# A change to a kernel

A Trainium2 kernel in Tile. Each change is traced through the code before it is run; then its result is given, and at the end why.

## The kernel

This version passes the check below. Parts that the changes do not touch are left out, as marked.

~~~python
from contextlib import ExitStack
import concourse.bass as bass
import concourse.tile as tile
from concourse import mybir, bass_isa
from concourse.masks import make_identity
from concourse._compat import with_exitstack
FP = mybir.dt.float32
BF = mybir.dt.bfloat16
I32 = mybir.dt.int32
AF = mybir.ActivationFunctionType
ALU = mybir.AluOpType
AX = mybir.AxisListType
DVE = mybir.EngineType.DVE
SP = mybir.EngineType.SP
PSUM = bass.MemoryType.PSUM
DRAM = bass.MemoryType.DRAM
P = 128
D = 128
H = 8
HD = 16
NT = 8
CH = NT * P
# ... lines 23 to 28 stand in the diff
KW = WN + KE
DB = D + H
PITCH = D + 4
VK = H * (HD + 1)
KV = 2 * D
# ... lines 34 to 37 left out
def kernel_body(ctx: ExitStack, tc: tile.TileContext, x, src, dst, eat, w, out):
    nc = tc.nc
    N = x.shape[0]
    EW = src.shape[1]
    NCH = EW // NT
    E = EW * P
    NW = -(-N // P)
    FULL = N // P
    TAIL = N - FULL * P
# ... lines 47 to 52 stand in the diff
    make_identity(nc, ident)
    iota_i = const.tile([P, P], I32, name="iota_i")
    nc.gpsimd.iota(iota_i, pattern=[[1, P]], base=0, channel_multiplier=0)
    iota_pi = const.tile([P, 1], I32, name="iota_pi")
    nc.gpsimd.iota(iota_pi, pattern=[[1, 1]], base=0, channel_multiplier=1)
    iota_j = const.tile([P, P], FP, name="iota_j")
    iota_p = const.tile([P, 1], FP, name="iota_p")
    eps_t = const.tile([P, 1], FP, name="eps_t")
    nc.vector.memset(eps_t, EPS)
    nc.vector.tensor_copy(iota_j, iota_i)
    nc.vector.tensor_copy(iota_p, iota_pi)
# ... lines 64 to 70 stand in the diff
    def centre(pool, t, n):
        mean = pool.tile([P, 2 * H], FP, name="mean")
        np_ = t.shape[0]
        nc.vector.tensor_reduce(mean[:np_, :n], t.rearrange("p (g c) -> p g c", c=HD), AX.X, ALU.add)
        nc.vector.scalar_tensor_tensor(
            t.rearrange("p (g c) -> p g c", c=HD), mean[:np_, :n, None].to_broadcast([np_, n, HD]),
            -1.0 / HD, t.rearrange("p (g c) -> p g c", c=HD), ALU.mult, ALU.add)
    rows = {}
    def load_row(queue, name):
        v = w[name]
        rows[name] = const.tile([P, D], FP, name=f"r_{name}")
        queue.dma_start(
            out=rows[name], in_=bass.AP(tensor=v.tensor, offset=v.offset, ap=[[0, P], [1, D]]))
    def attribute_rows(pool, i):
        t = pool.tile([5, D], FP, name="wcb")
        nc.sync.dma_start(out=t[0:4, :], in_=w[f"c{i}_w1"][2 * D:2 * D + 4, :])
        nc.sync.dma_start(out=t[4:5, :], in_=w[f"c{i}_b1"][None, :])
# ... lines 88 to 103 stand in the diff
    wc_d = {i: dram.tile([KE, D], FP, name=f"wc_d{i}") for i in (1, 2)}
    web_d = dram.tile([KE, DB], FP, name="web_d")
    dwl_d = dram.tile([P, EW], FP, name="dwl_d")
    dmod_d = dram.tile([P, EW], FP, name="dmod_d")
    rel_d = dram.tile([EW, P], FP, name="rel_d")
    nbs_d = dram.tile([EW, P], BF, name="nbs_d")
    nbe_d = dram.tile([EW, P], BF, name="nbe_d")
    dm0 = const.tile([P, EW], BF, name="dm0")
    ef = const.tile([P, EW], BF, name="ef")
    mask = const.tile([P, 2, NCH], FP, name="mask")
    nm2 = const.tile([P, 2, NCH], FP, name="nm2")
    lo_i = const.tile([P, NCH], I32, name="lo_i")
    w0_i = const.tile([P, NCH], I32, name="w0_i")
# ... lines 117 to 166 stand in the diff
        for i in range(-(-m // P)):
            n = min(P, m - i * P)
            nc.tensor.transpose(ps[:n, i, :], t[:, k + i * P:k + i * P + n], ident)
        if full:
            nc.scalar.activation(sb[:, :full, :], ps[:, :full, :], AF.Copy, scale=scale)
            queue.dma_start(
                out=d_[k:k + full * P, :].rearrange("(i q) p -> q i p", q=P), in_=sb[:, :full, :])
# ... lines 174 to 183 stand in the diff
            tc.tile_pool(name="ps_o", bufs=4, space=PSUM) as pso:
        A = h0
        if TAIL:
            nc.vector.memset(A[:, FULL, :], 0.0)
        d_i = pp.tile([P, EW], I32, name="d_i")
        prev_i = pp.tile([P, EW], I32, name="prev_i")
        step = 8
# ... lines 191 to 233 left out
            tp = pst.tile([P, 4, P], FP, name="tp")
# ... lines 235 to 249 left out
        tmp = pp.tile([P, EW], FP, name="tmp")
# ... lines 251 to 259 left out
        for a, (m, tT) in keep.items():
# ... lines 261 to 280 left out
            to_rows(rel, rel_d, 1.0, pst.tile([P, 4, P], FP, name="tp"), rp.tile([P, 4, P], FP, name="sb"), k, nc.scalar)
# ... lines 282 to 294 left out
        nc.vector.tensor_scalar(dm0, tmp, 1.0, None, ALU.subtract)
    NPK = 3
    pk = [const.tile([P, DB], FP, name=f"pk{j}") for j in range(NPK)]
    for t in pk:
        nc.vector.memset(t, 0.0)
# ... lines 300 to 309 stand in the diff
        hi_i = dp.tile([1, NCH], I32, name="hi_i")
        def bank():
            return ps.tile([P, 4, P], FP, name="nd", tag="nd")
        def as_row(t, to):
            for k in range(0, NCH, P):
                n = min(P, NCH - k)
                tp = bank()
# ... lines 317 to 319 left out
                tp = bank()
# ... lines 321 to 335 left out
            nc.vector.tensor_scalar(rows["qb"], rows["qb"], HD ** -0.5, None, ALU.mult)
# ... lines 337 to 343 left out
        def time():
# ... lines 345 to 352 left out
            tp = bank()
            for k in range(KT):
                teb = dp.tile([P, P], FP, name="teb")
                nc.vector.tensor_copy(teb, te[:, k:k + 1].to_broadcast([P, P]))
                nc.tensor.matmul(tp[:, 0, :], lhsT=teb, rhs=tmw[:, k, :], start=(k == 0), stop=(k == KT - 1))
            nc.vector.tensor_tensor(temb, tp[:, 0, :], rows["tm_b"], ALU.add)
# ... lines 359 to 364 stand in the diff
        nc.vector.memset(i2[0:1, 0:1], 0)
        nc.sync.dma_start(out=i2[1:113, :], in_=dst[0:112, :])
        nc.sync.dma_start(out=i2[113:P, :], in_=dst[112:P - 1, :])
        nc.sync.dma_start(out=i2[0:1, 1:], in_=dst[P - 1:P, :EW - 1])
# ... lines 369 to 401 left out
        as_row(red, row[:, 1, :])
        yield
        nc.vector.tensor_copy(hi_i, row[:, 1, :])
        nc.vector.tensor_scalar(hi_i, hi_i, 7, None, ALU.arith_shift_right)
        nc.vector.tensor_copy(row[:, 2, :], hi_i)
# ... lines 407 to 416 stand in the diff
        nc.vector.tensor_copy(f1, i2)
        yield
        nc.vector.scalar_tensor_tensor(f1, f1, 1.0, f2, ALU.add, ALU.mult)
        yield
        nc.vector.tensor_scalar(f1, f1, 1.0, None, ALU.subtract)
# ... lines 422 to 427 left out
    WHY = "a window of the table, by the prep above"
    def value(t, c, engine, top):
        return nc.values_load(t[0:1, c:c + 1] if isinstance(c, int) else t[0:1, bass.ds(c, 1)],
                              engines=[engine], min_val=0, max_val=top,
                              skip_runtime_bounds_check_because=WHY)
# ... lines 433 to 436 left out
        t = pools["ohT"].tile([P, LG, CH], FP, name="ohT")
# ... lines 438 to 451 left out
        k.ohT = pools[c // LG][:, c % LG, :]
        k.pk = pk[c % NPK]
        first = value(lo_i, c, SP, N - 1)
# ... lines 455 to 461 left out
    def gather(k, g, table_d, pause=True):
# ... lines 463 to 466 left out
        with ExitStack() as es:
            if rested and pause:
                es.enter_context(tc.issue_after(rested.pop().ins))
            for t in range(NT):
                last = start(t)
        if pause:
            with tc.issue_after(last.ins):
                for _ in range(REST):
                    last = nc.gpsimd.memset(nst2, 0.0)
                rested.append(last)
    def onehot(k, pools, iota):
        k.oh = pools["oh"].tile([P, NT, P], FP, name="oh")
# ... lines 479 to 484 stand in the diff
                              skip_runtime_bounds_check_because=why)
        lp = pools["left"]
        with tc.For_i(0, nout, 1) as c:
            n = nc.values_load(trips_i[0:1, bass.ds(c, 1)], min_val=0, max_val=NW,
                               skip_runtime_bounds_check_because=why)
            nc.vector.tensor_copy(kf, w0_f[:, bass.ds(c, 1)])
            with tc.For_i(0, n, 1) as r:
                k = Chunk()
                k.src = lp.tile([P, NT], I32, name="l_src")
                nc.sync.dma_start(out=k.src, in_=src[:, bass.ds(c * NT, NT)])
                dw = lp.tile([P, NT], FP, name="l_dw")
                nc.sync.dma_start(out=dw, in_=dwl_d[:, bass.ds(c * NT, NT)])
                k.dm = lp.tile([P, NT], FP, name="l_dm")
                nc.sync.dma_start(out=k.dm, in_=dmod_d[:, bass.ds(c * NT, NT)])
                nc.vector.tensor_scalar(k.dm, k.dm, 1.0, None, ALU.add)
                nc.vector.scalar_tensor_tensor(k.dm, dw, kf, k.dm, ALU.is_equal, ALU.mult)
                nc.vector.tensor_scalar(k.dm, k.dm, 1.0, None, ALU.subtract)
                nc.vector.tensor_scalar(kf, kf, 1.0, None, ALU.add)
                at = nc.values_load(w0_i[0:1, bass.ds(c, 1)], engines=[DVE, SP], min_val=0,
                                    max_val=NW - 1, skip_runtime_bounds_check_because=WHY)
                k.win = nc.s_assert_within(at + r, 0, NW - 1, skip_runtime_bounds_check_because=WHY)
                k.ea = lp.tile([KE, CH], FP, name="l_ea")
                nc.sync.dma_start(out=k.ea, in_=eat[:, bass.ds(c * CH, CH)])
                body(k)
    def left_rows(k, pools, rows_d, tag, shape, bufs):
        lp = pools["left"]
        k.rows = lp.tile([P, DB], FP, name="l_rows")
# ... lines 512 to 514 left out
        k.ohf = lp.tile([P, NT, P], FP, name="l_ohf")
        per = shape[1]
        for a in range(0, NT, per):
            n = min(per, NT - a)
            tp = pools["ps"].tile(shape, FP, name="l_tp", tag=tag, bufs=bufs)
# ... lines 520 to 538 stand in the diff
                ks[n + 1] = ahead(n + 1)
            if n > 4:
                next(aside, None)
            if n in ends:
                run = [ks.pop(c) for c in ends[n]]
                between(run)
                waiting += run
            steps = min([m for m in ends if m > n], default=n + 1) - n
# ... lines 547 to 557 stand in the diff
            nc.sync.dma_start(out=t[WN:KW, :D], in_=wc_d[i])
# ... lines 559 to 569 stand in the diff
            cps = ps_.tile([P, 4 * D], FP, name="cps")
            iota, gam, bet = (cps[:, j * D:(j + 1) * D] for j in range(3))
# ... lines 572 to 582 stand in the diff
                k.m = ps_.tile([P, NT, D], FP, name="m", tag="m", bufs=2)
                for t in range(NT):
                    for j, (lhs, rhs) in enumerate(terms):
                        nc.tensor.matmul(k.m[:, t, :], lhsT=lhs[:, t * P:(t + 1) * P], rhs=rhs,
                                         start=(j == 0), stop=(j == len(terms) - 1))
            def ahead(c):
# ... lines 589 to 594 left out
            def first(k, var, j, held=None):
                k.mt = k.h[:, :, :D]
                with behind(held):
                    nc.vector.tensor_tensor(k.mt, k.m, k.g, ALU.add)
                sq = wk.tile([P, NT, D], FP, name="sq")
# ... lines 600 to 609 stand in the diff
                    k.mt.rearrange("p t (g c) -> p t g c", c=HD), k.mt.rearrange("p t (g c) -> p t g c", c=HD),
                    k.rs.rearrange("p (t g) -> p t g", g=H)[:, :, :, None].to_broadcast([P, NT, H, HD]), ALU.mult)
                nc.vector.tensor_tensor(k.mt, k.mt, over_edges(gam), ALU.mult)
                nc.vector.tensor_tensor(k.mt, k.mt, over_edges(bet), ALU.add)
                return nc.scalar.activation(k.mt, k.mt, AF.Silu)
            def summed(k):
                k.u = ps_.tile([P, PITCH], FP, name="u", tag="u", bufs=2)
# ... lines 617 to 635 stand in the diff
            def by_window(k):
                k.uw = up.tile([P, 2, PITCH], FP, name="uw")
                for q in range(2):
                    nc.scalar.activation(k.uw[:, q, :wide], k.u[:, :wide], AF.Copy,
                                         scale=mask[:, q, k.c:k.c + 1])
# ... lines 641 to 644 left out
            def second(k):
                silu = normed(k)
                oh = onehot(k, pools, iota)
                summed(k)
                if len(state["late"]) > 1:
                    with tc.issue_after(oh.ins):
                        add_late(state["late"].pop(0))
                if state["sums"]:
                    with tc.issue_after(silu.ins):
# ... lines 654 to 664 stand in the diff
            nc.sync.dma_start(out=wcl, in_=wc_d[i])
            def left(k):
                left_rows(k, pools, a_d[i], "m", [P, NT, D], 2)
                k.g = gp.tile([P, NT, D], FP, name="g")
# ... lines 669 to 717 stand in the diff
    for t in pk:
        nc.sync.dma_start(out=t[WN:KW, :], in_=web_d)
# ... lines 720 to 729 stand in the diff
                qe = ps_.tile([P, TB, DB], FP, name="qe", tag="qe", bufs=3)
                for t in range(min(TB, NT - a)):
                    e = slice((a + t) * P, (a + t + 1) * P)
                    for j, (lhs, rhs) in enumerate(terms):
# ... lines 734 to 736 left out
        def logits(k, lg, held=None):
# ... lines 738 to 747 left out
            nc.vector.tensor_tensor(lg, l3, ebs, ALU.add)
        def ahead(c):
            k = loads(c, pools, a_d[3])
            k.g = gp.tile([P, NT, KV], FP, name="g")
            gather(k, k.g, kv_d)
# ... lines 753 to 759 stand in the diff
            logits(k, state["lg"][:, :, state["j"], :], held)
            state["j"] += 1
        def maxima(run, bp):
            n, c0 = len(run), run[0].c
            nb = {}
            for name, d_ in (("nbs", nbs_d), ("nbe", nbe_d)):
                nb[name] = bp.tile([G * H, CH], BF, name=name)
                for j in range(n):
                    c = c0 + j
                    nc.sync.dma_start(
                        out=nb[name][j * H:(j + 1) * H, :],
                        in_=d_[c * NT:(c + 1) * NT, :].rearrange("t p -> (t p)")[None, :].to_broadcast([H, CH]))
            lg, q = state["lg"], n * H
            fw = bp.tile([G * H, CH], FP, name="fw")
            half = CH // 2
            for a in range(2):
                lt = ps_.tile([G * H, 4, P], FP, name="lt", tag="blk")
                for t in range(4):
                    nc.tensor.transpose(lt[:q, t, :], lg[:, 4 * a + t, :n, :].rearrange("p c h -> p (c h)"), ident)
                at = slice(a * half, (a + 1) * half)
                nc.vector.tensor_tensor_scan(
                    fw[:q, at], nb["nbs"][:q, at], lt[:q].rearrange("p t e -> p (t e)"),
                    fw[:q, half - 1:half] if a else -BIG, ALU.add, ALU.max)
            nc.vector.tensor_tensor_scan(
                fw[:q, ::-1], nb["nbe"][:q, ::-1], fw[:q, ::-1], -BIG, ALU.add, ALU.max)
            rm = ps_.tile([P, NT, G, H], FP, name="rm", tag="blk")
            for t in range(NT):
                nc.tensor.transpose(rm[:, t, :n, :].rearrange("p c h -> p (c h)"), fw[:q, t * P:(t + 1) * P], ident[:q, :q])
            wl = wk.tile([P, NT, G, H], FP, name="wl")
            e3 = ef[:, c0 * NT:(c0 + n) * NT].rearrange("p (c t) -> p t c", t=NT)
            for t in range(NT):
                nc.vector.tensor_tensor(
                    wl[:, t, :n, :], rm[:, t, :n, :], e3[:, t, :, None].to_broadcast([P, n, H]), ALU.mult)
            nc.vector.tensor_tensor(lg[:, :, :n, :], lg[:, :, :n, :], rm[:, :, :n, :], ALU.subtract)
            pe = ps_.tile([P, NT, G, H], FP, name="pe", tag="pe")
            nc.scalar.activation(pe[:, :, :n, :], lg[:, :, :n, :], AF.Exp)
            for j, k in enumerate(run):
                k.pe, k.wl = pe[:, :, j, :], wl[:, :, j, :]
            state["j"] = 0
# ... lines 799 to 830 left out
        t3 = flat.rearrange("p (w c) -> p w c", c=VK)
# ... lines 832 to 843 left out
        def second(k):
# ... lines 845 to 856 left out
            state["sums"].append(k)
            return v
        def flush():
            if state["late"]:
                add_late(state["late"].pop())
# ... lines 862 to 869 stand in the diff
        def left(k):
            lp = pools["left"]
            left_rows(k, pools, a_d[3], "qe", [P, TB, DB], 3)
            k.g = gp.tile([P, NT, KV], FP, name="g")
            gather(k, k.g, kv_d, pause=False)
            k.qe = []
            products(k, [(k.ohf.rearrange("p t e -> p (t e)"), k.rows), (k.ea, webl)])
            lg = lp.tile([P, NT, H], FP, name="l_lg")
# ... lines 878 to 895 left out
            nc.vector.tensor_scalar(lg, lg, 0.0, None, ALU.min)
            k.pe = lp.tile([P, NT, H], FP, name="l_pe")
            nc.scalar.activation(k.pe, lg, AF.Exp)
            weighted(k)
            sums(k, VK)
# ... lines 901 to 937 stand in the diff
def kernel(**inputs):
    import numpy as np
    import concourse.bacc as bacc
    from concourse.bass_utils import run_bass_kernel_spmd
    x, src, dst, ea = (np.ascontiguousarray(inputs[n]) for n in ("x", "src", "dst", "edge_attr_4"))
    n_edges = src.shape[0]
    chunks = -(-n_edges // CH)
    def columns(a, fill):
        flat = np.full((chunks * CH,), fill, a.dtype)
# ... lines 947 to 963 left out
~~~

## The check

Each version is built for the chip and then run in the instruction-level simulator with its race detector on. The run must end, and the outputs must be finite and agree with the reference within bounds. A version can fail by a data race, a semaphore race, a deadlock, NaN or inf, wrong values, a read of memory that it has not written, or a refusal by the build. The simulator fills memory that was never written with NaN and refuses most reads of bytes that still belong to an earlier tile. Tile gives a tile its slot at its first write; tiles of one tag take their slots in the order in which the code first writes them, while other ready work may be reordered; a deadlock over slots is found when the kernel is built.

## Change 1, to the kernel above

~~~diff
--- before.py
+++ after.py
@@ -23,6 +23,7 @@
 REST = 4
 G = 8
 GC = 2
+BN = 4
 LG = 2
 WN = 112
 KE = 5
@@ -47,6 +48,10 @@
     const = ctx.enter_context(tc.tile_pool(name="const", bufs=1))
     tab = ctx.enter_context(tc.tile_pool(name="tab", bufs=1))
     dram = ctx.enter_context(tc.tile_pool(name="dram", bufs=1, space=DRAM))
+    gpc = ctx.enter_context(ExitStack())
+    gp_conv = gpc.enter_context(tc.tile_pool(name="gpc", bufs=4))
+    hpc = gpc.enter_context(tc.tile_pool(name="hpc", bufs=1))
+    h0 = hpc.tile([P, NW, D], FP, name="h0")
     def by_chunk(t):
         return t.rearrange("p (c t) -> p c t", t=NT)
     ident = const.tile([P, P], FP, name="ident")
@@ -64,7 +69,7 @@
     minus_p = const.tile([P, 1], FP, name="minus_p")
     nc.vector.tensor_scalar(minus_p, iota_p, -1.0, None, ALU.mult)
     src_i = const.tile([P, EW], I32, name="src_i")
-    wab = {i: const.tile([P, 2 * D], FP, name=f"wab_{i}") for i in (1, 2)}
+    wab = {i: hpc.tile([P, 2 * D], FP, name=f"wab_{i}") for i in (1, 2)}
     def load_wab(i):
         for j in range(2):
             nc.sync.dma_start(out=wab[i][:, j * D:(j + 1) * D], in_=w[f"c{i}_w1"][j * D:(j + 1) * D, :])
@@ -88,16 +93,13 @@
         centre(pool, t, H)
         nc.sync.dma_start(out=wc_d[i], in_=t)
     flat = tab.tile([P, (NW + 1) * VK], FP, name="flat")
-    S = flat[:, :(NW + 1) * D].rearrange("p (w c) -> p w c", c=D)
     U = flat[:, :(NW + 1) * PITCH].rearrange("p (w c) -> p w c", c=PITCH)
     T = flat.rearrange("p (w h c) -> p w h c", h=H, c=HD + 1)
-    icnt = tab.tile([P, NW], FP, name="icnt")
-    some_e = tab.tile([P, NW], FP, name="some_e")
+    cnt = tab.tile([P, 2, NW], FP, name="cnt")
     M = tab.tile([P, NW + 1, H], FP, name="M")
-    nst = tab.tile([P, NW * H], FP, name="nst")
     nst2 = tab.tile([P, NW * H], FP, name="nst2")
     kf = tab.tile([P, 1], FP, name="kf")
-    h2_d = dram.tile([P, NW * D], FP, name="h2_d")
+    h2_d = dram.tile([NW * P, D], FP, name="h2_d")
     a_d = {i: dram.tile([(NW + 1) * P, D], FP, name=f"a_d{i}") for i in (1, 2, 3)}
     b_d = {i: dram.tile([NW * P, D], FP, name=f"b_d{i}") for i in (1, 2)}
     kv_d = dram.tile([NW * P, KV], FP, name="kv_d")
@@ -117,50 +119,12 @@
     w0_f = const.tile([P, NCH], FP, name="w0_f")
     trips_i = const.tile([1, NCH], I32, name="trips_i")
     nout_i = const.tile([1, 1], I32, name="nout_i")
-    def norm(t, tmp, g, scale_bias):
-        c = D // g
-        tv = t[:, :NW, :].rearrange("p w (g c) -> p (w g) c", c=c)
-        qv = tmp[:, :NW, :].rearrange("p w (g c) -> p (w g) c", c=c)
-        n = NW * g
-        nc.vector.tensor_reduce(nst[:, :n], tv, AX.X, ALU.add)
-        nc.vector.scalar_tensor_tensor(
-            tv, nst[:, :n, None].to_broadcast([P, n, c]), -1.0 / c, tv, ALU.mult, ALU.add)
-        nc.scalar.activation(qv, tv, AF.Square)
-        nc.vector.tensor_reduce(nst[:, :n], qv, AX.X, ALU.add)
-        nc.scalar.activation(nst2[:, :n], nst[:, :n], AF.Sqrt, bias=eps_t, scale=1.0 / c)
-        nc.vector.reciprocal(nst[:, :n], nst2[:, :n])
-        nc.vector.tensor_tensor(tv, tv, nst[:, :n, None].to_broadcast([P, n, c]), ALU.mult)
-        t3 = t[:, :NW, :]
-        for r, op in zip(scale_bias, (ALU.mult, ALU.add)):
-            nc.vector.tensor_tensor(t3, t3, r[:, None, :].to_broadcast([P, NW, D]), op)
-    def project(t, rhs, take):
-        n = rhs.shape[-1]
-        per = 512 // n
-        with tc.tile_pool(name="pj", bufs=3) as pj, \
-                tc.tile_pool(name="pj_t", bufs=2, space=PSUM) as pjt, \
-                tc.tile_pool(name="pj_o", bufs=4, space=PSUM) as pjo:
-            for a in range(0, NW, 4):
-                m = min(4, NW - a)
-                tp = pjt.tile([P, 4, P], FP, name="tp")
-                for i in range(m):
-                    nc.tensor.transpose(tp[:, i, :], t[:, a + i, :D], ident)
-                tT = pj.tile([P, 4, P], FP, name="tT")
-                nc.scalar.copy(tT[:, :m, :], tp[:, :m, :])
-                for b in range(0, m, per):
-                    q = min(per, m - b)
-                    o = pjo.tile([P, per, n], FP, name="o")
-                    for i in range(q):
-                        nc.tensor.matmul(o[:, i, :], lhsT=tT[:, b + i, :], rhs=rhs, start=True, stop=True)
-                    take(pj, a + b, q, o)
+    NWD = max(0, (NW - 8) // BN * BN)
+    plans = {}
+    at_i = {i: const.tile([1, NCH], I32, name=f"at_i{i}") for i in (1, 3)}
+    fix_i = {i: const.tile([1, 2], I32, name=f"fix_i{i}") for i in (1, 3)}
     def by_node(table_d, wi, m):
         return table_d[wi * P:(wi + m) * P, :].rearrange("(w p) c -> p w c", p=P)
-    def make_ab(t, i):
-        def take(pj, wi, m, o):
-            ab = pj.tile([P, 2, 2 * D], FP, name="ab")
-            nc.scalar.copy(ab[:, :m, :], o[:, :m, :])
-            nc.sync.dma_start(out=by_node(a_d[i], wi, m), in_=ab[:, :m, :D])
-            nc.scalar.dma_start(out=by_node(b_d[i], wi, m), in_=ab[:, :m, D:])
-        project(t, wab[i], take)
     def to_rows(t, d_, scale, ps, sb, k, queue):
         m = min(4 * P, EW - k)
         full = m // P
@@ -174,10 +138,6 @@
         if n < P:
             nc.scalar.activation(sb[:n, i, :], ps[:n, i, :], AF.Copy, scale=scale)
             queue.dma_start(out=d_[k + i * P:k + m, :], in_=sb[:n, i, :])
-    gpc = ctx.enter_context(ExitStack())
-    gp_conv = gpc.enter_context(tc.tile_pool(name="gpc", bufs=4))
-    hpc = gpc.enter_context(tc.tile_pool(name="hpc", bufs=1))
-    h0 = hpc.tile([P, NW, D], FP, name="h0")
     with tc.tile_pool(name="node0", bufs=1) as np_, tc.tile_pool(name="prep", bufs=1) as pp, \
             tc.tile_pool(name="rot", bufs=3) as rt, tc.tile_pool(name="rows", bufs=2) as rp, \
             tc.tile_pool(name="ps_t", bufs=3, space=PSUM) as pst, \
@@ -300,10 +260,80 @@
     temb = const.tile([P, D], FP, name="temb")
     squares = {n: const.tile([P, D], FP, name=f"w_{n}") for n in ("c1_w2", "c2_w2", "ow")}
     qkv_t = const.tile([P, 3, D], FP, name="qkv_t")
+    def spread(n, g):
+        sizes = [g] * max(0, (n - 5) // g)
+        rest = n - sum(sizes)
+        while rest:
+            s = min(max(rest // 2, 1), g)
+            sizes.append(s)
+            rest -= s
+        return sizes
+    def steps_of(g):
+        ends, n = {}, 0
+        for s in spread(NCH, g):
+            ends[n + s] = list(range(n, n + s))
+            n += s
+        waiting, done, through = 0, 0, []
+        for n in range(NCH + 1):
+            waiting += len(ends.get(n, ()))
+            steps = min([m for m in ends if m > n], default=n + 1) - n
+            k = -(-waiting // steps)
+            waiting, done = waiting - k, done + k
+            through.append(done)
+        return ends, through
+    def plan_batches(i):
+        ends, through = steps_of(G if i == 3 else GC)
+        out = []
+        for n in range(8, NCH - 3, 8):
+            n += 4 if i == 3 else 0
+            if NWD and n + 5 < NCH and (i == 3 or (n in ends and len(ends.get(n + 4, ())) == GC)):
+                out.append((n, max(through[n] - 3, 0)))
+        return out
+    for i in (1, 3):
+        plans[i] = plan_batches(i)
     def deferred(dp, ps):
         def tiles(*names):
             return [dp.tile([P, EW], t, name=n) for n, t in names]
         i1, i2, f1, f2 = tiles(("i1", I32), ("i2", I32), ("f1", FP), ("f2", BF))
+        def batches():
+            later = dp.tile([1, NCH + 1], FP, name="later")
+            zero = dp.tile([1, NCH], FP, name="zero")
+            nc.vector.memset(zero, 0.0)
+            nc.vector.memset(later[:, NCH:], float(NWD))
+            nc.vector.tensor_tensor_scan(
+                later[:, NCH - 1::-1], zero, w0_f[0:1, ::-1], float(NWD), ALU.add, ALU.min)
+            yield
+            nc.vector.memset(zero, float(BN))
+            for i, p in plans.items():
+                if not p:
+                    nc.vector.memset(last[i], 0.0)
+                    continue
+                row = dp.tile([1, NCH], FP, name="brow")
+                for j, (_, k) in enumerate(p):
+                    nc.vector.tensor_copy(row[:, j:j + 1], later[:, k:k + 1])
+                yield
+                n = len(p)
+                row2 = dp.tile([1, NCH], FP, name="brow2")
+                nc.vector.tensor_tensor_scan(row2[:, :n], zero[:, :n], row[:, :n], 0.0, ALU.add, ALU.min)
+                nc.vector.tensor_copy(last[i], row2[:, n - 1:n])
+                nc.vector.tensor_scalar(row[:, :n], row2[:, :n], float(BN), 0.0, ALU.subtract, ALU.max)
+                nc.vector.tensor_copy(at_i[i][:, :n], row[:, :n])
+                yield
+        def to_mend():
+            for i in plans:
+                t = dp.tile([1, 2], FP, name="mend")
+                q = dp.tile([1, 1], I32, name="mend_i")
+                nc.vector.tensor_scalar(t[:, 0:1], last[i], -1.0, float(NWD + BN - 1), ALU.mult, ALU.add)
+                nc.vector.tensor_copy(q, t[:, 0:1])
+                nc.vector.tensor_scalar(q, q, BN.bit_length() - 1, None, ALU.arith_shift_right)
+                nc.vector.tensor_copy(t[:, 0:1], q)
+                nc.vector.tensor_scalar(t[:, 1:2], most, float(NWD // BN) / NCH, None, ALU.mult)
+                nc.vector.tensor_tensor(t[:, 1:2], t[:, 0:1], t[:, 1:2], ALU.max)
+                nc.vector.tensor_tensor(t[:, 0:1], t[:, 1:2], most, ALU.max)
+                nc.vector.tensor_scalar(t[:, 0:1], t[:, 0:1], 1.0, None, ALU.min)
+                nc.vector.tensor_copy(fix_i[i], t)
+        last = {i: dp.tile([1, 1], FP, name=f"last{i}") for i in plans}
+        most = dp.tile([1, 1], FP, name="most")
         red = dp.tile([P, NCH], FP, name="redd")
         is_end = dp.tile([P, 2], FP, name="is_end")
         row = dp.tile([1, 4, NCH], FP, name="row")
@@ -359,6 +389,7 @@
         weights()
         nc.vector.tensor_scalar(nm2, mask, 1.5, 2 * BIG, ALU.subtract, ALU.mult)
         yield
+        yield from batches()
         yield from time()
         yield
         nc.sync.dma_start(out=i1, in_=dst)
@@ -407,10 +438,11 @@
         nc.vector.tensor_tensor(row[:, 2, :], row[:, 2, :], w0_f[0:1, :], ALU.subtract)
         nc.vector.scalar_tensor_tensor(row[:, 2, :], row[:, 2, :], 1.0, row[:, 0, :], ALU.add, ALU.mult)
         nc.vector.tensor_copy(trips_i, row[:, 2, :])
-        most = dp.tile([1, 1], FP, name="most")
         nc.vector.tensor_reduce(most, row[:, 2, :], AX.X, ALU.max)
         nc.vector.tensor_scalar(most, most, 0.5, float(NCH), ALU.is_gt, ALU.mult)
         nc.vector.tensor_copy(nout_i, most)
+        yield
+        to_mend()
         yield
         nc.vector.tensor_scalar(i2, i1, 7, None, ALU.arith_shift_right)
         yield
@@ -479,6 +511,16 @@
         return nc.vector.tensor_tensor(
             k.oh, iota[:, None, :].to_broadcast([P, NT, P]),
             k.dm[:, :, None].to_broadcast([P, NT, P]), ALU.is_equal)
+    def mend(i, body, pools, batch):
+        why = "a count of loops, by the prep above"
+        some = nc.values_load(fix_i[i][0:1, 0:1], min_val=0, max_val=1, skip_runtime_bounds_check_because=why)
+        with tc.For_i(0, some, 1):
+            leftovers(body, pools)
+            if NWD:
+                n = nc.values_load(fix_i[i][0:1, 1:2], min_val=0, max_val=NWD // BN,
+                                   skip_runtime_bounds_check_because=why)
+                with tc.For_i(0, n, 1) as r:
+                    batch(nc.s_assert_within(NWD - BN - r * BN, 0, NWD - BN, skip_runtime_bounds_check_because=WHY))
     def leftovers(body, pools):
         why = "a count of loops, by the prep above"
         nout = nc.values_load(nout_i[0:1, 0:1], min_val=0, max_val=NCH,
@@ -520,19 +562,8 @@
             for t in range(n):
                 nc.tensor.transpose(tp[:, t, :P], k.oh[:, a + t, :], ident)
             nc.scalar.copy(k.ohf[:, a:a + n, :], tp[:, :n, :P])
-    def spread(n, g):
-        sizes = [g] * max(0, (n - 5) // g)
-        rest = n - sum(sizes)
-        while rest:
-            s = min(max(rest // 2, 1), g)
-            sizes.append(s)
-            rest -= s
-        return sizes
-    def pipeline(ahead, first, between, second, flush, g, aside=iter(())):
-        ends, n = {}, 0
-        for s in spread(NCH, g):
-            ends[n + s] = list(range(n, n + s))
-            n += s
+    def pipeline(ahead, first, between, second, flush, g, aside, beside):
+        ends, _ = steps_of(g)
         ks, waiting = {0: ahead(0)}, []
         for n in range(NCH + 1):
             if n + 1 < NCH:
@@ -547,11 +578,172 @@
             held = None
             for _ in range(-(-len(waiting) // steps)):
                 held = second(waiting.pop(0))
+            beside(n)
             if n < NCH:
                 first(ks[n], held)
         for _ in aside:
             pass
         flush()
+    class Nodes:
+        def __init__(self, pool, bank):
+            self.pool, self.bank = pool, bank
+        def tile(self, m, tag, **kw):
+            return self.pool.tile([P, BN, D], FP, name=f"n_{tag}", tag=tag, **kw)[:, :m, :]
+        def turned(self, t, m):
+            tp = self.bank()
+            for j in range(m):
+                nc.tensor.transpose(tp[:, j, :], t[:, j, :], ident)
+            out = self.tile(m, "x")
+            nc.scalar.copy(out, tp[:, :m, :])
+            return out
+        def times(self, tT, m, rhs):
+            o = self.bank()
+            for j in range(m):
+                nc.tensor.matmul(o[:, j, :], lhsT=tT[:, j, :], rhs=rhs, start=True, stop=True)
+            return o[:, :m, :]
+        def deviates(self, A, m):
+            g = A.rearrange("p w (g c) -> p (w g) c", c=HD)
+            n = m * H
+            mean = self.pool.tile([P, BN * H], FP, name="n_mean")[:, :n]
+            nc.vector.tensor_reduce(mean, g, AX.X, ALU.add)
+            nc.vector.scalar_tensor_tensor(
+                g, mean[:, :, None].to_broadcast([P, n, HD]), -1.0 / HD, g, ALU.mult, ALU.add)
+            sq = self.tile(m, "x")
+            nc.scalar.activation(sq, A, AF.Square)
+            self.sq = sq.rearrange("p w (g c) -> p (w g) c", c=HD)
+        def scaled(self, A, m, g, b):
+            n = m * H
+            v = A.rearrange("p w (g c) -> p (w g) c", c=HD)
+            nc.vector.tensor_tensor(v, v, self.rs[:, :n, None].to_broadcast([P, n, HD]), ALU.mult)
+            for r, op in ((g, ALU.mult), (b, ALU.add)):
+                nc.vector.tensor_tensor(A, A, rows[r][:, None, :].to_broadcast([P, m, D]), op)
+    def rows_of(table_d, w, m):
+        at = bass.ds(w * P, m * P) if not isinstance(w, int) else slice(w * P, (w + m) * P)
+        return table_d[at, :].rearrange("(w p) c -> p w c", p=P)
+    def span(w, m):
+        return bass.ds(w, m) if not isinstance(w, int) else slice(w, w + m)
+    def conv_nodes(b, i, w, m):
+        at = span(w, m)
+        c = b.pool.tile([P, 2, BN], FP, name="n_c")
+        if i == 1:
+            nc.vector.tensor_scalar(c[:, 0, :m], U[:, at, D], 1.0, None, ALU.max)
+            nc.vector.tensor_scalar(c[:, 1, :m], U[:, at, D], 1.0, None, ALU.min)
+            nc.vector.reciprocal(c[:, 0, :m], c[:, 0, :m])
+            nc.vector.tensor_copy(cnt[:, :, at], c[:, :, :m])
+        else:
+            nc.vector.tensor_copy(c[:, :, :m], cnt[:, :, at])
+        st = b.tile(m, "x")
+        nc.vector.tensor_tensor(st, U[:, at, :D], c[:, 0, :m, None].to_broadcast([P, m, D]), ALU.mult)
+        yield
+        tT = b.turned(st, m)
+        yield
+        o = b.times(tT, m, squares[f"c{i}_w2"])
+        A = b.tile(m, "A")
+        for j in range(m):
+            nc.vector.scalar_tensor_tensor(
+                A[:, j, :], rows[f"c{i}_b2"], c[:, 1, j:j + 1], o[:, j, :], ALU.mult, ALU.add)
+        b.deviates(A, m)
+        yield
+        nc.vector.tensor_reduce(b.var, b.sq, AX.X, ALU.add)
+        yield "root"
+        b.scaled(A, m, f"n{i}_g", f"n{i}_b")
+        nc.scalar.activation(A, A, AF.Silu)
+        yield
+        if i == 1:
+            nc.vector.tensor_tensor(A, A, temb[:, None, :].to_broadcast([P, m, D]), ALU.add)
+        else:
+            nc.vector.tensor_tensor(A, A, h0[:, at, :], ALU.add)
+            nc.sync.dma_start(out=rows_of(h2_d, w, m), in_=A)
+        tT = b.turned(A, m)
+        yield
+        if i == 1:
+            for half, d_ in ((1, b_d[2]), (0, a_d[2])):
+                o = b.times(tT, m, wab[2][:, half * D:(half + 1) * D])
+                t = b.tile(m, "x")
+                nc.scalar.copy(t, o)
+                nc.sync.dma_start(out=rows_of(d_, w, m), in_=t)
+                yield
+        else:
+            kv = b.pool.tile([P, BN, KV], FP, name="n_kv")[:, :m, :]
+            for j, r in enumerate(("kb", "vb", "qb")):
+                o = b.times(tT, m, qkv_t[:, (1, 2, 0)[j], :])
+                t = kv[:, :, j * D:(j + 1) * D] if j < 2 else b.tile(m, "x")
+                nc.vector.tensor_tensor(t, o, rows[r][:, None, :].to_broadcast([P, m, D]), ALU.add)
+                if j == 1:
+                    nc.sync.dma_start(out=rows_of(kv_d, w, m), in_=kv)
+                if j == 2:
+                    nc.sync.dma_start(out=rows_of(a_d[3], w, m), in_=t)
+                yield
+    def attention_nodes(b, w, m):
+        at = span(w, m)
+        rec = b.pool.tile([P, BN, H], FP, name="n_rec")[:, :m, :]
+        nc.vector.tensor_scalar(rec, T[:, at, :, HD], 1e-6, None, ALU.max)
+        nc.vector.reciprocal(rec, rec)
+        st = b.tile(m, "x")
+        nc.vector.tensor_tensor(
+            st.rearrange("p w (h c) -> p w h c", c=HD), T[:, at, :, :HD],
+            rec[:, :, :, None].to_broadcast([P, m, H, HD]), ALU.mult)
+        hx = [b.pool.tile([P, BN, D], FP, name=f"n_{n}") for n in ("h2", "xr")]
+        nc.sync.dma_start(out=hx[0][:, :m, :], in_=rows_of(h2_d, w, m))
+        whole = m if not isinstance(w, int) else min(m, FULL - w)
+        if whole > 0:
+            nc.sync.dma_start(out=hx[1][:, :whole, :], in_=rows_of(x, w, whole))
+        if whole < m:
+            nc.sync.dma_start(out=hx[1][:TAIL, whole, :], in_=x[FULL * P:N, :])
+        yield
+        tT = b.turned(st, m)
+        yield
+        o = b.times(tT, m, squares["ow"])
+        A = b.tile(m, "A")
+        nc.vector.tensor_tensor(A, o, rows["ob"][:, None, :].to_broadcast([P, m, D]), ALU.add)
+        b.deviates(A, m)
+        yield
+        nc.vector.tensor_reduce(b.var, b.sq, AX.X, ALU.add)
+        yield "root"
+        b.scaled(A, m, "an_g", "an_b")
+        nc.vector.tensor_tensor(A, A, hx[0][:, :m, :], ALU.add)
+        yield
+        if whole > 0:
+            nc.vector.tensor_tensor(A[:, :whole, :], A[:, :whole, :], hx[1][:, :whole, :], ALU.add)
+            nc.sync.dma_start(out=rows_of(out, w, whole), in_=A[:, :whole, :])
+        if whole < m:
+            nc.vector.tensor_tensor(A[:TAIL, whole, :], A[:TAIL, whole, :], hx[1][:TAIL, whole, :], ALU.add)
+            nc.sync.dma_start(out=out[FULL * P:N, :], in_=A[:TAIL, whole, :])
+    def nodes_of(b, i, w, m):
+        return attention_nodes(b, w, m) if i == 3 else conv_nodes(b, i, w, m)
+    def own_root(b, n):
+        sd = b.pool.tile([P, n], FP, name="n_sd")
+        nc.scalar.activation(sd, b.var, AF.Sqrt, bias=eps_t, scale=1.0 / HD)
+        b.rs = b.pool.tile([P, n], FP, name="n_rs")
+        nc.vector.reciprocal(b.rs, sd)
+    def batch_at_once(b, i, w):
+        b.var = b.pool.tile([P, BN * H], FP, name="n_var")
+        for r in nodes_of(b, i, w, BN):
+            if r == "root":
+                own_root(b, BN * H)
+    def last_nodes(i):
+        with tc.tile_pool(name="lastn", bufs=1) as lp, tc.tile_pool(name="lastp", bufs=6, space=PSUM) as ps:
+            n = NW - NWD
+            var, sd, rs = (lp.tile([P, n * H], FP, name=f"ln_{t}") for t in ("var", "sd", "rs"))
+            going = []
+            for a in range(0, n, 3):
+                m = min(3, n - a)
+                b = Nodes(lp_of(lp, a), lambda: ps.tile([P, BN, D], FP, name="ln_ps"))
+                b.var = var[:, a * H:(a + m) * H]
+                b.rs = rs[:, a * H:(a + m) * H]
+                going.append(nodes_of(b, i, NWD + a, m))
+            while going:
+                still = [(g, r) for g, r in ((g, next(g, StopIteration)) for g in going) if r is not StopIteration]
+                if any(r == "root" for _, r in still):
+                    nc.scalar.activation(sd, var, AF.Sqrt, bias=eps_t, scale=1.0 / HD)
+                    nc.vector.reciprocal(rs, sd)
+                going = [g for g, _ in still]
+    class lp_of:
+        def __init__(self, pool, a):
+            self.pool, self.a = pool, a
+        def tile(self, shape, dtype, name, tag=None):
+            rot = {} if tag != "x" else {"bufs": 2}
+            return self.pool.tile(shape, dtype, name=f"{name}_{self.a}", tag=f"{tag or name}_{self.a}", **rot)
     def conv(i):
         nc.vector.memset(U, 0.0)
         for t in pk:
@@ -559,11 +751,11 @@
         wide = D + 1 if i == 1 else D
         with ExitStack() as es:
             pool = lambda n, b, **kw: es.enter_context(tc.tile_pool(name=f"{n}{i}", bufs=b, **kw))
-            pools = {"ohT": pool("ohT", 2), "oh": pool("oh", 3),
+            pools = {"ohT": pool("ohT", 2), "oh": pool("oh", 2),
                      "ps": pool("ps", 1, space=PSUM)}
             hp, gp, wk, vp, up = pool("hp", 1), gp_conv, pool("wk", 2), pool("vp", 2), pool("up", 4)
             ps_ = pools["ps"]
-            hs = [hp.tile([P, NT, PITCH], FP, name=f"h{j}") for j in range(GC + 4)]
+            hs = [hp.tile([P, NT, PITCH], FP, name=f"h{j}") for j in range(GC + 3)]
             if i == 1:
                 for h in hs:
                     nc.vector.memset(h[:, :, D], 1.0)
@@ -572,11 +764,12 @@
             rs_ps = cps[:, 3 * D:]
             for t, s in ((iota, iota_j), (gam, rows[f"c{i}_g"]), (bet, rows[f"c{i}_bt"])):
                 nc.vector.tensor_copy(t, s)
+            np_, nd = pool("np", 1), pool("nd", 1, space=PSUM)
+            nodes = Nodes(np_of(np_), lambda: nd.tile([P, BN, D], FP, name="nd", tag="nd"))
             side = es.enter_context(ExitStack())
             aside = iter(())
             if i == 1:
-                aside = deferred(side.enter_context(tc.tile_pool(name="dp", bufs=1)),
-                                 side.enter_context(tc.tile_pool(name="nd", bufs=1, space=PSUM)))
+                aside = deferred(side.enter_context(tc.tile_pool(name="dp", bufs=1)), nd)
             def over_edges(r):
                 return r[:, None, :].to_broadcast([P, NT, D])
             def hidden(k, terms):
@@ -600,10 +793,14 @@
                 nc.scalar.activation(sq, k.mt, AF.Square)
                 return lambda: nc.vector.tensor_reduce(
                     var[:, j * NT * H:(j + 1) * NT * H], sq.rearrange("p t (g c) -> p (t g) c", c=HD), AX.X, ALU.add)
-            def deviations(n, var):
-                sd = vp.tile([P, GC * NT * H], FP, name="sd")
-                nc.scalar.activation(sd[:, :n], var[:, :n], AF.Sqrt, bias=eps_t, scale=1.0 / HD)
+            NV = GC * NT * H
+            def deviations(n, var, also=0):
+                sd = vp.tile([P, NV + BN * H], FP, name="sd")
+                nc.scalar.activation(sd[:, :n + also], var[:, :n + also], AF.Sqrt, bias=eps_t, scale=1.0 / HD)
                 nc.vector.reciprocal(rs_ps[:, :n], sd[:, :n])
+                if also:
+                    nodes.rs = np_.tile([P, BN * H], FP, name="n_rs")
+                    nc.vector.reciprocal(nodes.rs, sd[:, NV:])
                 return rs_ps
             def normed(k):
                 nc.vector.tensor_tensor(
@@ -617,19 +814,20 @@
                 for t in range(NT):
                     nc.tensor.matmul(k.u[:, :wide], lhsT=k.oh[:, t, :], rhs=k.h[:, t, :wide],
                                      start=(t == 0), stop=(t == NT - 1))
-            state = {"sums": [], "late": [], "var": None, "j": 0, "reduce": []}
+            state = {"sums": [], "late": [], "var": None, "j": 0, "reduce": [], "batch": iter(()), "root": False}
             def first_step(k, held):
                 for f in state["reduce"]:
                     f()
                 if state["j"] == 0:
-                    state["var"] = vp.tile([P, GC * NT * H], FP, name="var")
+                    state["var"] = vp.tile([P, NV + BN * H], FP, name="var")
                 state["reduce"] = [first(k, state["var"], state["j"], held)]
                 state["j"] += 1
             def between(run):
                 for f in state["reduce"]:
                     f()
                 state["reduce"] = []
-                rs = deviations(len(run) * NT * H, state["var"])
+                rs = deviations(len(run) * NT * H, state["var"], BN * H if state["root"] else 0)
+                state["root"] = False
                 for j, k in enumerate(run):
                     k.rs = rs[:, j * NT * H:(j + 1) * NT * H]
                 state["j"] = 0
@@ -654,11 +852,20 @@
                         by_window(state["sums"].pop())
                 state["sums"].append(k)
                 return oh
+            starts = {n: j for j, (n, _) in enumerate(plans[1])}
+            def beside(n):
+                if n in starts:
+                    w = nc.values_load(at_i[1][0:1, starts[n]:starts[n] + 1], engines=[DVE, SP], min_val=0,
+                                       max_val=max(NWD - BN, 0), skip_runtime_bounds_check_because=WHY)
+                    state["batch"] = conv_nodes(nodes, i, w, BN)
+                elif state["var"] is not None:
+                    nodes.var = state["var"][:, NV:]
+                state["root"] |= next(state["batch"], None) == "root"
             def flush():
                 by_window(state["sums"].pop())
                 for k in state["late"]:
                     add_late(k)
-            pipeline(ahead, first_step, between, second, flush, GC, aside)
+            pipeline(ahead, first_step, between, second, flush, GC, aside, beside)
             side.close()
             pools["left"] = pool("left", 1)
             wcl = pools["left"].tile([KE, D], FP, name="wcl")
@@ -669,49 +876,23 @@
                 gather(k, k.g, b_d[i], pause=False)
                 k.h = hs[0]
                 hidden(k, [(k.ohf.rearrange("p t e -> p (t e)"), k.rows[:, :D]), (k.ea, wcl)])
-                var = vp.tile([P, GC * NT * H], FP, name="var")
+                var = vp.tile([P, NV + BN * H], FP, name="var")
                 first(k, var, 0)()
                 k.rs = deviations(NT * H, var)[:, :NT * H]
                 normed(k)
                 summed(k)
                 s = U[:, bass.ds(k.win, 1), :wide].rearrange("p o c -> p (o c)")
                 nc.vector.tensor_tensor(s, s, k.u[:, :wide], ALU.add)
-            leftovers(left, pools)
-    def after_conv(i, A):
-        st = U[:, :NW, :D]
-        if i == 1:
-            nc.vector.tensor_scalar(icnt, U[:, :NW, D], 1.0, None, ALU.max)
-            nc.vector.reciprocal(icnt, icnt)
-            nc.vector.tensor_scalar(some_e, U[:, :NW, D], 1.0, None, ALU.min)
-        nc.vector.tensor_tensor(st, st, icnt[:, :, None].to_broadcast([P, NW, D]), ALU.mult)
-        def take(pj, wi, m, o):
-            for j in range(m):
-                nc.vector.scalar_tensor_tensor(
-                    A[:, wi + j, :], rows[f"c{i}_b2"], some_e[:, wi + j:wi + j + 1], o[:, j, :], ALU.mult, ALU.add)
-        project(U, squares[f"c{i}_w2"], take)
-        norm(A, S, H, (rows[f"n{i}_g"], rows[f"n{i}_b"]))
-        nc.scalar.activation(A[:, :NW, :], A[:, :NW, :], AF.Silu)
+            mend(1, left, pools, lambda w: batch_at_once(nodes, i, w))
+        last_nodes(i)
+    class np_of:
+        def __init__(self, pool):
+            self.pool = pool
+        def tile(self, shape, dtype, name, tag=None):
+            rot = {} if tag != "x" else {"bufs": 2}
+            return self.pool.tile(shape, dtype, name=name, tag=tag or name, **rot)
     conv(1)
-    with tc.tile_pool(name="node1", bufs=1) as np_:
-        A = np_.tile([P, NW + 1, D], FP, name="A")
-        after_conv(1, A)
-        nc.vector.tensor_tensor(A[:, :NW, :], A[:, :NW, :], temb[:, None, :].to_broadcast([P, NW, D]), ALU.add)
-        make_ab(A, 2)
     conv(2)
-    with tc.tile_pool(name="node2", bufs=1) as np_:
-        A = np_.tile([P, NW + 1, D], FP, name="A")
-        after_conv(2, A)
-        nc.vector.tensor_tensor(A[:, :NW, :], A[:, :NW, :], h0, ALU.add)
-        nc.sync.dma_start(out=h2_d, in_=A[:, :NW, :].rearrange("p w c -> p (w c)"))
-        def take_qkv(pj, wi, m, o):
-            q = pj.tile([P, D], FP, name="q")
-            nc.vector.tensor_tensor(q, o[:, 0, :D], rows["qb"], ALU.add)
-            nc.sync.dma_start(out=a_d[3][wi * P:(wi + 1) * P, :], in_=q)
-            kv = pj.tile([P, KV], FP, name="kv")
-            nc.vector.tensor_tensor(kv[:, :D], o[:, 0, D:2 * D], rows["kb"], ALU.add)
-            nc.vector.tensor_tensor(kv[:, D:], o[:, 0, 2 * D:], rows["vb"], ALU.add)
-            nc.scalar.dma_start(out=kv_d[wi * P:(wi + 1) * P, :], in_=kv)
-        project(A, qkv_t.rearrange("p k c -> p (k c)"), take_qkv)
     gpc.close()
     nc.vector.memset(flat, 0.0)
     nc.vector.memset(M, -BIG)
@@ -720,10 +901,11 @@
     with ExitStack() as es:
         pool = lambda n, b, **kw: es.enter_context(tc.tile_pool(name=f"{n}a", bufs=b, **kw))
         pools = {"oh": pool("oh", 2), "ps": pool("ps", 1, space=PSUM)}
-        gp, wk, vp = pool("gp", G + 3), pool("wk", 2), pool("vp", 2)
+        gp, wk, vp = pool("gp", G + 2), pool("wk", 2), pool("vp", 2)
         ps_ = pools["ps"]
         iota = ps_.tile([P, D], FP, name="iota")
         nc.vector.tensor_copy(iota, iota_j)
+        nodes = Nodes(np_of(pool("np", 1)), lambda: ps_.tile([P, BN, D], FP, name="nd", tag="blk"))
         TB = 3
         def products(k, terms):
             for a in range(0, NT, TB):
@@ -753,7 +935,7 @@
             k.qe = []
             products(k, [(k.ohT[:KW], k.pk[:KW])])
             return k
-        state = {"sums": [], "late": [], "lg": None, "j": 0}
+        state = {"sums": [], "late": [], "lg": None, "j": 0, "batch": iter(())}
         def first(k, held):
             if state["j"] == 0:
                 state["lg"] = wk.tile([P, NT, G, H], FP, name="lg")
@@ -862,8 +1044,17 @@
             k = state["sums"].pop()
             merge_late(k)
             add_late(k)
+        starts = {n: j for j, (n, _) in enumerate(plans[3])}
+        def beside(n):
+            if n in starts:
+                w = nc.values_load(at_i[3][0:1, starts[n]:starts[n] + 1], engines=[DVE, SP], min_val=0,
+                                   max_val=max(NWD - BN, 0), skip_runtime_bounds_check_because=WHY)
+                nodes.var = nodes.pool.tile([P, BN * H], FP, name="n_var")
+                state["batch"] = attention_nodes(nodes, w, BN)
+            if next(state["batch"], None) == "root":
+                own_root(nodes, BN * H)
         with tc.tile_pool(name="bpa", bufs=1) as bp, tc.tile_pool(name="ohTa", bufs=2) as pools["ohT"]:
-            pipeline(ahead, first, lambda run: maxima(run, bp), second, flush, G)
+            pipeline(ahead, first, lambda run: maxima(run, bp), second, flush, G, iter(()), beside)
         pools["left"] = pool("left", 1)
         webl = pools["left"].tile([KE, DB], FP, name="webl")
         nc.sync.dma_start(out=webl, in_=web_d)
@@ -901,37 +1092,8 @@
             tt = t3[:, bass.ds(k.win, 1), :]
             merge(k, M[:, bass.ds(k.win, 1), :], None, cm[:, None, :], 1)
             add(k, tt, 1)
-        leftovers(left, pools)
-    with tc.tile_pool(name="node3", bufs=1) as np_:
-        A = np_.tile([P, NW + 1, D], FP, name="A")
-        n3 = nst.rearrange("p (w h) -> p w h", h=H)
-        nc.vector.tensor_scalar(n3, T[:, :NW, :, HD], 1e-6, None, ALU.max)
-        nc.vector.reciprocal(nst2, nst)
-        r3 = nst2.rearrange("p (w h) -> p w h", h=H)
-        nc.vector.tensor_tensor(
-            A[:, :NW, :].rearrange("p w (h c) -> p w h c", c=HD), T[:, :NW, :, :HD],
-            r3[:, :, :, None].to_broadcast([P, NW, H, HD]), ALU.mult)
-        def take_o(pj, wi, m, o):
-            nc.vector.tensor_tensor(
-                A[:, wi:wi + m, :], o[:, :m, :], rows["ob"][:, None, :].to_broadcast([P, m, D]), ALU.add)
-        project(A, squares["ow"], take_o)
-        norm(A, S, H, (rows["an_g"], rows["an_b"]))
-        with tc.tile_pool(name="fin", bufs=2) as fp:
-            nc.sync.dma_start(out=S[:, :NW, :].rearrange("p w c -> p (w c)"), in_=h2_d)
-            nc.vector.tensor_tensor(A[:, :NW, :], A[:, :NW, :], S[:, :NW, :], ALU.add)
-            step = 8
-            for a in range(0, NW, step):
-                b = min(a + step, FULL)
-                xt = fp.tile([P, step, D], FP, name="xt")
-                if b > a:
-                    nc.sync.dma_start(out=xt[:, :b - a, :], in_=x[a * P:b * P, :].rearrange("(w p) c -> p w c", p=P))
-                    nc.vector.tensor_tensor(xt[:, :b - a, :], xt[:, :b - a, :], A[:, a:b, :], ALU.add)
-                    nc.scalar.dma_start(out=out[a * P:b * P, :].rearrange("(w p) c -> p w c", p=P), in_=xt[:, :b - a, :])
-                if TAIL and a <= FULL < a + step:
-                    i = FULL - a
-                    nc.sync.dma_start(out=xt[:TAIL, i, :], in_=x[FULL * P:N, :])
-                    nc.vector.tensor_tensor(xt[:TAIL, i, :], xt[:TAIL, i, :], A[:TAIL, FULL, :], ALU.add)
-                    nc.scalar.dma_start(out=out[FULL * P:N, :], in_=xt[:TAIL, i, :])
+        mend(3, left, pools, lambda w: batch_at_once(nodes, 3, w))
+    last_nodes(3)
 _WEIGHTS = ['t_emb', 'c1_w1', 'c1_b1', 'c1_g', 'c1_bt', 'c1_w2', 'c1_b2', 'c2_w1', 'c2_b1', 'c2_g',
             'c2_bt', 'c2_w2', 'c2_b2', 'tm_w', 'tm_b', 'n1_g', 'n1_b', 'n2_g', 'n2_b', 'qw', 'qb',
             'kw', 'kb', 'vw', 'vb', 'ew', 'eb', 'ow', 'ob', 'an_g', 'an_b']
~~~

### Trace

1. Hunks in order.
- `BN = 4`; pools `gpc`, `hpc` and `h0` open earlier, and `wab` moves into `hpc`.
- `S`, `icnt`, `some_e`, `nst` go; `cnt [P,2,NW]` comes. `h2_d` becomes `[NW*P, D]`.
- `norm`, `project`, `make_ab` go; `NWD`, `plans`, `at_i`, `fix_i` come.
- `spread` moves up; `steps_of`, `plan_batches`, `batches`, `to_mend` and `mend` are new.
- `pipeline` gains `beside(n)`, called once per n.
- `Nodes`, `conv_nodes`, `attention_nodes`, `last_nodes` replace the node phases. They use tags `x` (2 slots), `A`, `n_c`, `n_kv`, and PSUM tags `nd`, `ln_ps`, `blk`.
- conv: `oh` 3 to 2, `hs` GC+4 to GC+3, `var`/`sd` widened by `BN*H`, pools `np` and `nd` added.
- Attention: `gp` G+3 to G+2, `beside` added; the tail phase becomes `last_nodes(3)`.

2. PSUM in conv. Banks named: `cps` 4·128·4 = 2048 bytes, 1 bank; `m` [P,8,128] fp32 is 4 KiB, 2 banks × 2 slots = 4; `u` 2 slots, 2 banks; `nd` 1. Total 8, exactly the bank count in the Trainium skill's page on PSUM. The pool `nd` existed before only in conv 1; it is now shared with `deferred`. It fits.

3. One `nd` slot serves `turned` and `times`. In `turned` the ScalarE copy reads the bank before the next tile is first written. In `times` the consumer is emitted before the next `bank()`. No tile is held across another `nd` allocation, so one slot does not close a cycle.

4. `x` has two slots. Conv 1 sequence: st #1, tT #2, sq #3, tT #4, t #5, t #6. #3 takes the slot of #1, last read by the transposes. #6 can take the slot of #4; its copy reads `o`, which follows the last matmul on #4. For conv 2 `t` is #5, after the reads of #3. No deadlock here.

5. `last_nodes`: NW−NWD is 8 to 11 when NW ≥ 8, groups of at most 3, hence at most 4 groups. The `ln_ps` pool has 6 slots; each tile is read inside the step that makes it. `var` slices cover all n·H before the single Sqrt, because all groups yield "root" in the same round. That agrees.

6. `at_i` values. `later` is a suffix minimum of `w0_f`, capped at NWD. The scan takes min(previous + 4, row); `at` is end − 4, at least 0. If the first end is 2, `at` is 0 and rows 2, 3 are computed early; the next end, at most 6, starts at 2 or below and recomputes them. For full progress, ends 4, 8, 12 give starts 0, 4, 8, with no overlap.

7. `plan_batches(1)`. With GC = 2, `spread` gives sizes of 2 and `ends` at 2, 4, 6 and so on. So n = 8, 16, 24, ... qualify wherever `len(ends.get(n + 4, ())) == GC`. Starts are eight steps apart. `plans[1]` serves both conv 1 and conv 2, since `starts` reads `plans[1]` for either i.

8. Root timing. A batch started at n yields "root" on its fourth `next`, at n+3. `state["var"]` was made at `first_step` of n+2. `between` at n+4 calls `deviations` with `also = BN*H`, and the fifth `next` at n+4 uses `nodes.rs`. The order in `pipeline` is between, second, beside, first, so the reciprocal is emitted first. That closes.

9. Does a batch finish before the next start? `beside` runs one `next` per n. Conv 1: st at n, turned at n+1, deviates n+2, reduce n+3, scaled n+4, turned n+5, b half n+6, a half n+7. Eight steps, so everything is emitted when n+8 replaces the generator.

10. Conv 2 has the same six, then `for j, r in enumerate(("kb", "vb", "qb"))` with a `yield` per trip: kb at n+6, vb and the `kv_d` store at n+7, qb at n+8. At n+8 the test `if n in starts:` is met first, and `state["batch"] = conv_nodes(nodes, i, w, BN)` drops the old generator. The ninth `next` never comes. The dropped code is `nc.sync.dma_start(out=rows_of(a_d[3], w, m), in_=t)`.
   With starts 8, 16, 24: batch 8 (rows 0..3) gets steps at 8 to 15, and its q is lost; batch 16 likewise. Only the last batch reaches its ninth step.

11. Does another writer fill those rows of `a_d[3]`? The old `take_qkv` store is removed. `last_nodes(2)` writes from NWD up. `mend` reruns all NWD // BN batches through `batch_at_once` where `most` is above zero; otherwise the count is (NWD + 3 − last) >> 2, rows counted from the top. When the batches keep pace, `last` equals NWD, `some` is 0 and nothing is redone. The printed lines hold no other store of these rows; the shape of NCH stands in left-out inputs, but two starts suffice (NCH of 22 or more).

12. Reader: attention `loads(c, pools, a_d[3])` fetches the window rows into `pk` from SP, and `products` multiplies `k.ohT` by `k.pk`. Unwritten DRAM rows carry NaN, and a one-hot zero times NaN is still NaN, so logits, Exp and the sums are spoiled.

13. `attention_nodes` has six steps within eight, so it finishes. With G = 8 its starts are 12, 20, ..., and `own_root` needs no `between`. `nodes` there shares tag `blk` with `lt` and `rm`, each consumed in turn.

14. Overlapping writes of `out` by successive batches go through one SP queue. The Trainium skill's DMA page says one queue does not order two writes; whether the builder orders them on this argument is not shown. This remains a possibility only, and needs overlapping batches.

15. Space: `flat`, `h0` and `wab` are alive throughout the convs with `np` added, and several tiles dropped. The total cannot be formed.

16. Weighing: the lost q store of step 10 holds on every schedule whenever two conv batches are planned and no leftovers force a full rerun. The values read are never written, so NaN should reach the logits, with a reported read of unwritten memory as the near alternative. The overlap on `out` and SBUF space rank below. The forecast is a failure by NaN.

Verdict before the run: it produces NaN or inf (chance of passing: 17 in 100).

### Result

The version produced NaN or inf.

~~~text
NonfiniteError: a_d3_98 has 14336 nan elements, 100%
~~~

## Trying a fix

Step 10 names it: conv 2's batches lose their q store to `a_d[3]`. The 14336 NaNs are 112 rows (`WN`) of 128 columns, entirely unwritten. `flush` has the same slip: `n + 5 < NCH` admits a last batch with only seven calls. Both places must drain the generator.

~~~diff
--- before.py
+++ after.py
@@ -856,4 +856,6 @@
             def beside(n):
                 if n in starts:
+                    for _ in state["batch"]:
+                        pass
                     w = nc.values_load(at_i[1][0:1, starts[n]:starts[n] + 1], engines=[DVE, SP], min_val=0,
                                        max_val=max(NWD - BN, 0), skip_runtime_bounds_check_because=WHY)
@@ -863,4 +865,6 @@
                 state["root"] |= next(state["batch"], None) == "root"
             def flush():
+                for _ in state["batch"]:
+                    pass
                 by_window(state["sums"].pop())
                 for k in state["late"]:
~~~

Each old generator is past "root" when drained, so only its remaining projections and stores are emitted, with one `nd` bank at a time and no new tile names. SBUF and PSUM totals stay. Conv 1 already emits its eight steps between starts. The remaining risk is in attention, which the NaN hid: the shared `blk` slot, overlapping stores to `out`, and node batches started before their windows are complete. Chance of passing: 77 in 100.

The patched version passed the check.

The run confirms that draining cures the loss in the simulator; it was not made on a chip. Of the two drains, the rows of a batch dropped at a start need the one in `beside`; neither ran alone. "Both places must drain the generator" is too strong: between starts, emitting two projections in one step would also do. At a start, the old batch's q projection is now emitted together with the new batch's first step. The rest of the change stays.

## Why change 1 failed

The rule comes from the code: a Python generator traces instructions only while it is advanced, so a store behind a `next` that never comes is in no program, and no dependency can stand in for it. Before the change `project` called `take_qkv` for every window in a plain loop, so no row depended on a count of steps.

A chip would be harmed as well (not run): unless `mend` reruns those batches, no instruction that is executed writes their q rows, those shared with the last batch apart, so attention would use whatever the DRAM held.

The trace in hindsight. Step 10 decided it, and steps 11 and 12 followed the loss to its reader. The message names the table itself, so the spoiled logits of steps 12 and 16 are not what was reported.

A claim in step 10 that the plan does not secure: "Only the last batch reaches its ninth step". The plan guarantees only `n + 5 < NCH`, and the loop ends at n = NCH. So a last batch is sure of seven calls; with NCH 22 and start 16 the calls run from 16 to 22, and vb and qb are both lost. Step 9 looked only at the next start and missed the same for conv 1's a half, the eighth call.

Step 13 recounts correctly: six calls, at least seven available.

Step 3 rested partly on left-out `deferred` lines, step 12 on left-out load lines. The patched version settles PSUM and SBUF space. It keeps step 14's overlapping stores unchanged; whether they overlapped is not shown.

To carry over. When work is split into generator steps that a pipeline advances once per trip, count the yields for every branch against the trips before the next start and before the loop's end, and check that something drains the rest.
